# A change to a kernel

A Trainium2 kernel in raw Bass. Each change is traced through the code before it is run; then its result is given, and at the end why.

## The kernel

This version passes the check below. Parts that the changes do not touch are left out, as marked.

~~~python
from contextlib import ExitStack
import concourse.bass as bass
from concourse import mybir
F32 = mybir.dt.float32
BF16 = mybir.dt.bfloat16
U32 = mybir.dt.uint32
ALU = mybir.AluOpType
ACT = mybir.ActivationFunctionType
AX = mybir.AxisListType
P = 128
EPS = 1e-5
def build_layer(nc, xT, x, Wq, Wdown, bdown, Wup, Wout, biases, w_router, W1, b1, W2, out,
                x1_dram, score_dram, chosen_dram, proc_dram):
    N, D = out.shape
    H, DH = 16, D // 16
    L = Wdown.shape[1]
    F = W1.shape[1]
    S = 1024
    B = N // S
    TB = S // P
    K = S // 2
    SB_ = K // P
    KD = D // P
    FT = F // P
    PAIRS = H * H * DH
    ZROW = B * K
    TILES = B * TB
    QH_POOL = 9
    PG_POOL = 9
    SCALE = float(DH) ** -0.5
    with ExitStack() as ctx:
        def sb(name, shape, dt=F32):
            return ctx.enter_context(nc.sbuf_tensor(name, shape, dt))
        def ps(name):
            return ctx.enter_context(nc.psum_tensor(name, [P, 512], F32))
        def sem(name):
            return ctx.enter_context(nc.semaphore(name))
# ... lines 38 to 53 left out
        after = sb("after", [P, P])
# ... lines 55 to 82 left out
        rank_f = sb("rank_f", [P, TB])
        rank_u = sb("rank_u", [P, TB], U32)
        chosen = sb("chosen", [P, TB])
        route_f = sb("route_f", [P, TB])
        route = [sb(f"route{i}", [P, TB], U32) for i in range(3)]
        gate_exp = sb("gate_exp", [P, TB])
        gate = [sb(f"gate{i}", [P, TB]) for i in range(3)]
        slot_base = sb("slot_base", [P, 1])
        x1_batch = sb("x1_batch", [P, TB, D])
        chosen_x = sb("chosen_x", [P, SB_, D])
# ... lines 93 to 104 left out
        psQ, psKV, psO, psW, psF0, psF1, psP, psR = [ps(n) for n in
            ("psQ", "psKV", "psO", "psW", "psF0", "psF1", "psP", "psR")]
# ... lines 107 to 111 left out
        score_stored, row_loaded, batch_loaded = sem("score_stored"), sem("row_loaded"), sem("batch_loaded")
        chosen_scattered, chosen_loaded = sem("chosen_scattered"), sem("chosen_loaded")
        zero_stored = sem("zero_stored")
        proc_stored = [sem(f"proc_stored{i}") for i in range(2)]
        x1_back_loaded = [sem(f"x1_back_loaded{i}") for i in range(2)]
        out_stored = [sem(f"out_stored{i}") for i in range(2)]
        upd_gathered = [sem(f"upd_gathered{i}") for i in range(2)]
        passed = {"DVE": sem("dve_passed"), "Pool": sem("pool_passed"), "SP": sem("sp_passed")}
# ... lines 120 to 123 left out
        qk_pool, qk_dve, logits_ready = sem("qk_pool"), sem("qk_dve"), sem("logits_ready")
        max_ready, exp_ready = sem("max_ready"), sem("exp_ready")
        inv_ready, probs_ready = sem("inv_ready"), sem("probs_ready")
        pv_pool, pv_dve, oT_made, oT_copied = sem("pv_pool"), sem("pv_dve"), sem("oT_made"), sem("oT_copied")
# ... lines 128 to 130 left out
        gated_ready, z_ready, zstats_ready = sem("gated_ready"), sem("z_ready"), sem("zstats_ready")
        zmv_ready, zvar_ready, zrstd_ready = sem("zmv_ready"), sem("zvar_ready"), sem("zrstd_ready")
        out_ready = sem("out_ready")
        score_kept, compared, ranked = sem("score_kept"), sem("compared"), sem("ranked")
        rank_added = sem("rank_added")
        rank_step, routed, shifted_route, gate_exped = sem("rank_step"), sem("routed"), sem("shifted_route"), sem("gate_exped")
        chosenT_made, chosenT_copied = sem("chosenT_made"), sem("chosenT_copied")
        hid_made, hid_ready, proc_made, proc_ready = sem("hid_made"), sem("hid_ready"), sem("proc_made"), sem("proc_ready")
        def wait(eng, s, value):
            if not (isinstance(value, int) and value <= 0):
                eng.wait_ge(s, value)
        def wait_alone(eng, s, value):
            wait(eng, s, value)
            if not isinstance(value, int):
                eng.sem_inc(passed[eng.engine.name], 1)
        N_PROJ, N_REST = 5, 6
        N_ZERO = 1 + 2 * B * K // S
        QK, SM, PV, OUT, NORM = 1, 2, 3, 4, 5
        LAST = 3 * TB
        FIRST = 4
        def has(T, lag):
            return not isinstance(T, int) or 0 <= T - lag < TILES
        def batch(b, lag):
            return not isinstance(b, int) or 0 <= b - lag < B
        def program(eng, step):
            for b in range(FIRST):
                for t in range(TB):
                    step(b, t)
            with eng.Fori(FIRST, B) as b:
                for t in range(TB):
                    step(b, t)
            for b in range(B, B + 4):
                for t in range(TB):
                    step(b, t)
        def hidden_tiles(t):
            return (2 * t - 2, 2 * t - 1) if 1 <= t <= 4 else ()
        def slot_tiles(t):
            return {5: (0,), 6: (1,), 7: (2, 3)}.get(t, ())
        block = ctx.enter_context(nc.Block())
        @block.sync
        def _(sp):
            def load_xT(T, t):
                wait_alone(sp, lat_made, T - 3)
                wait_alone(sp, q_made, T - 3)
                sp.dma_start(xT_sb[:, t % 4, :, :], xT[bass.ds(T * P, P), :].rearrange("k (a n) -> k a n", a=KD)
                             ).then_inc(xT_loaded[t % 4], 16)
            sp.dma_start(wdown_sb[:], Wdown.rearrange("(a k) n -> k a n", a=KD)).then_inc(proj_loaded, 16)
            load_xT(0, 0)
            sp.dma_start(bdown_sb[:], bdown).then_inc(proj_loaded, 16)
            sp.dma_start(wq_sb[:], Wq.rearrange("(a k) n -> k a n", a=KD)).then_inc(proj_loaded, 16)
            sp.dma_start(bias_sb[:], biases).then_inc(proj_loaded, 16)
            sp.dma_start(wup_sb[:], Wup).then_inc(proj_loaded, 16)
# ... lines 183 to 195 left out
            def step(b, t):
                T = b * TB + t
                if has(T, 0):
                    load_xT(T + 2, t + 2)
                if has(T, OUT - 1):
                    i = T - OUT + 1
                    c = (t - OUT + 1) % 4
                    wait_alone(sp, resid_ready, i - 3)
                    sp.dma_start(x_sb[:, c, :], x[bass.ds(i * P, P), :]).then_inc(x_loaded[c], 16)
                if has(T, LAST):
                    f = T - LAST
                    wait_alone(sp, z_ready, f - 1)
                    sp.dma_start(x1_back[:, t % 2, :], x1_dram[bass.ds(f * P, P), :]
                                 ).then_inc(x1_back_loaded[t % 2], 16)
                if has(T, LAST + 2):
                    f = T - LAST - 2
                    wait_alone(sp, out_ready, f + 1)
                    sp.dma_start(out[bass.ds(f * P, P), :], out_sb[:, t % 2, :]).then_inc(out_stored[t % 2], 16)
                if has(T, NORM):
                    i = T - NORM
                    c = (t - NORM) % 4
                    wait_alone(sp, x1_ready, i + 1)
                    sp.dma_start(x1_dram[bass.ds(i * P, P), :], x1_sb[:, c, :]).then_inc(x1_stored[c], 16)
                if batch(b, 1) and t == 4:
                    wait_alone(sp, score_kept, b)
                    sp.dma_start(score_dram.rearrange("a (t p) -> (a p) t", p=P), score_old[:],
                                 allow_slow_non_contiguous=True).then_inc(score_stored, 16)
                    wait_alone(sp, score_stored, 16 * b)
                    wait_alone(sp, compared, TB * (b - 1))
                    sp.dma_start(score_row[:], score_dram.broadcast_to([P, S])).then_inc(row_loaded, 16)
                if batch(b, 1) and t == 5:
                    for c in range(4):
                        wait_alone(sp, x1_stored[c], 16 * TB // 4 * b)
                    wait_alone(sp, chosen_scattered, 16 * TB * (b - 1))
                    sp.dma_start(x1_batch[:], x1_dram[bass.ds((b - 1) * S, S), :].rearrange("(n p) d -> p n d", p=P)
                                 ).then_inc(batch_loaded, 16)
                if batch(b, 2) and t == 0:
                    wait_alone(sp, chosen_scattered, 16 * TB * (b - 1))
                    wait_alone(sp, chosenT_made, KD * (b - 2))
                    sp.dma_start(chosen_x[:], chosen_dram.rearrange("(s p) d -> p s d", p=P)
                                 ).then_inc(chosen_loaded, 16)
                if batch(b, 2):
                    if t == 5 and isinstance(b, int) and b == 2:
                        sp.wait_ge(zero_stored, 16 * N_ZERO)
                    for s in slot_tiles(t):
                        n = (b - 2) * SB_ + s
                        wait_alone(sp, proc_ready, n + 1)
                        sp.dma_start(proc_dram[bass.ds(n * P, P), :], proc_sb[:, s % 2, :]
                                     ).then_inc(proc_stored[s % 2], 16)
                if isinstance(b, int) and b == 0 and t == 0:
                    sp.wait_ge(dve_consts, 1)
                    sp.dma_start(proc_dram[ZROW:ZROW + 1, :], zero_rows[0:1, 0:D]).then_inc(zero_stored, 16)
                    rows = S // 2
                    for n in range(B * K // rows):
                        sp.dma_start(proc_dram[n * rows:(n + 1) * rows, :].rearrange("(p a) d -> p (a d)", p=P),
                                     zero_rows[:]).then_inc(zero_stored, 16)
            program(sp, step)
            for c in range(2):
                sp.wait_ge(out_stored[c], 16 * TILES // 2)
                sp.wait_ge(proc_stored[c], 16 * B * SB_ // 2)
                sp.wait_ge(xT_loaded[c], 16 * (TILES // 4 + 1))
            for c in range(4):
                sp.wait_ge(x1_stored[c], 16 * TILES // 4)
        @block.tensor
        def _(pe):
            def bias_rows(acc, n):
                pe.matmul(acc[:, 0:D], ones_parts[:], bias_parts[:, n * D:(n + 1) * D], start=True, stop=False)
            def step(b, t):
                T = b * TB + t
# ... lines 265 to 291 left out
                if has(T, 0):
                    wait(pe, lat_copied, T + 1)
                    pe.matmul(psKV[:], latT_sb[:], wup_sb[:], start=True, stop=True).then_inc(kv_made, 1)
                if batch(b, 2) and t == 1:
                    wait(pe, chosen_loaded, 16 * (b - 1))
                    wait(pe, hid_ready, (b - 2) * FT)
                    for a in range(KD):
                        for s in range(SB_):
                            mm = pe.transpose(psF[a][:, s * P:(s + 1) * P], chosen_x[:, s, a * P:(a + 1) * P], ident[:])
                        mm.then_inc(chosenT_made, 1)
                if batch(b, 2):
                    for f in hidden_tiles(t):
                        n = (b - 2) * FT + f
                        wait(pe, hid_ready, n - 1)
                        if f < 2:
                            wait(pe, chosenT_copied, KD * (b - 1))
                        for a in range(KD):
                            mm = pe.matmul(psF[f % 2][:], w1_sb[:, a, f * P:(f + 1) * P], chosenT[:, a, :],
                                           start=(a == 0), stop=(a == KD - 1))
                        mm.then_inc(hid_made, 1)
                    for s in slot_tiles(t):
                        n = (b - 2) * SB_ + s
                        wait(pe, hid_ready, (b - 1) * FT)
                        wait(pe, proc_ready, n)
                        bias_rows(psP, 2)
                        for f in range(FT):
                            mm = pe.matmul(psP[:, 0:D], hidT[:, f, s * P:(s + 1) * P], w2_sb[:, f, :],
                                           start=False, stop=(f == FT - 1))
                        mm.then_inc(proc_made, 1)
                if has(T, PV):
                    i = T - PV
                    u = (t - PV) % 2
                    wait(pe, oT_copied, i)
                    for a in range(KD):
                        for n, g in enumerate([*range(PG_POOL, H), *range(PG_POOL)]):
                            if a == 0 and n == 0:
                                wait(pe, pv_dve, i + 1)
                            if a == 0 and g == 0:
                                wait(pe, pv_pool, i + 1)
                            mm = pe.matmul(psO[:, a * P:(a + 1) * P],
                                           pv_prod[:, u, g * D + a * P:g * D + (a + 1) * P], ident[:],
                                           start=(n == 0), stop=(n == H - 1), is_transpose=True)
                    mm.then_inc(oT_made, 1)
                if batch(b, 1) and t in (4, 5):
                    for j in range(4 * t - 16, 4 * t - 12):
                        wait(pe, compared, TB * (b - 1) + j + 1)
                        if j == 0:
                            wait(pe, ranked, b - 1)
                        for n in range(TB):
                            mm = pe.matmul(psR[:, n:n + 1], beats[:, j % 2, n * P:(n + 1) * P], ones_col[:],
                                           start=(j == 0 and n == 0), stop=False, skip_group_check=True)
                        mm = pe.matmul(psR[:, j:j + 1], ties[:, j % 2, :], ones_col[:],
                                       start=False, stop=(j == TB - 1), skip_group_check=True)
                        mm.then_inc(rank_added, 1)
            pe.wait_ge(proj_loaded, 16 * N_PROJ)
            pe.wait_ge(consts_ready, 1)
# ... lines 348 to 350 left out
        def _(act):
            def step(b, t):
                T = b * TB + t
                if has(T, 0):
                    wait(act, lat_made, T + 1)
                    wait(act, kv_made, T)
                    nc.scalar.activation(latT_sb[0:L, :], psKV[0:L, 0:P], ACT.Identity, bias=bdown_sb[:]
                                         ).then_inc(lat_copied, 1)
                    wait(act, q_made, T + 1)
                    wait(act, qk_dve, T - 1)
                    wait(act, qk_pool, T - 1)
                    nc.scalar.activation(q_sb[:, t % 2, :], psQ[:, 0:D], ACT.Copy, scale=SCALE).then_inc(q_copied, 1)
                    wait(act, kv_made, T + 1)
                    wait(act, pv_dve, T - 3)
                    wait(act, pv_pool, T - 3)
                    nc.scalar.activation(kv_sb[:, t % 4, :], psKV[:], ACT.Copy).then_inc(kv_copied, 1)
                if batch(b, 1) and t == 5:
                    wait(act, score_kept, b)
                    wait(act, routed, b - 1)
                    nc.scalar.activation(gate_exp[:], score_old[:], ACT.Exp, scale=-1.0).then_inc(gate_exped, 1)
                if has(T, SM):
                    i = T - SM
                    wait(act, max_ready, i + 1)
                    wait(act, probs_ready, i)
                    for h in range(H):
                        e = nc.scalar.activation(expo[:, h * H:(h + 1) * H], logits[:, h * H:(h + 1) * H], ACT.Exp,
                                                 bias=neg_max[:, h:h + 1], accum_out=row_sum[:, h:h + 1])
                    e.then_inc(exp_ready, 1)
                if has(T, LAST):
                    f = T - LAST
                    wait(act, upd_gathered[t % 2], 16 * ((b - 3) * (TB // 2) + t // 2 + 1))
                    wait(act, shifted_route, 2 * (b - 1))
                    wait(act, z_ready, f)
                    nc.scalar.activation(upd_gated[:], upd[:, t % 2, :], ACT.Copy, scale=gate[2][:, t:t + 1]
                                         ).then_inc(gated_ready, 1)
                if batch(b, 2):
                    if t == 1:
                        for a in range(KD):
                            wait(act, chosenT_made, KD * (b - 2) + a + 1)
                            wait(act, hid_made, (b - 2) * FT)
                            nc.scalar.activation(chosenT[:, a, :], psF[a][:], ACT.Copy).then_inc(chosenT_copied, 1)
                    for f in hidden_tiles(t):
                        wait(act, hid_made, (b - 2) * FT + f + 1)
                        wait(act, proc_made, (b - 2) * SB_)
                        nc.scalar.activation(hidT[:, f, :], psF[f % 2][:], ACT.Gelu_apprx_tanh,
                                             bias=b1_sb[:, f:f + 1]).then_inc(hid_ready, 1)
                    for s in slot_tiles(t):
                        wait(act, proc_made, (b - 2) * SB_ + s + 1)
                        wait(act, proc_stored[s % 2], 16 * ((b - 2) * (SB_ // 2) + s // 2))
                        nc.scalar.activation(proc_sb[:, s % 2, :], psP[:, 0:D], ACT.Copy).then_inc(proc_ready, 1)
                if has(T, PV):
                    i = T - PV
                    wait(act, oT_made, i + 1)
                    wait(act, attn_made, i)
                    nc.scalar.activation(oT_sb[:], psO[:, 0:D].rearrange("p (a n) -> p a n", a=KD), ACT.Copy
                                         ).then_inc(oT_copied, 1)
            act.wait_ge(proj_loaded, 16 * N_PROJ)
            program(act, step)
        def heads(ap, h0, h1):
            return ap.rearrange("p (h d) -> p h d", h=H)[:, h0:h1, :].unsqueeze(2).broadcast_to([P, h1 - h0, H, DH])
        def qk_products(eng, t, h0, h1):
            u = t % 2
            keys = kv_sb[:, t % 4, :].rearrange("p (g e) -> p g e", g=H)[:, :, 0:DH]
            return eng.tensor_tensor(
                qk_prod[:, u, h0 * H * DH:h1 * H * DH].rearrange("p (h g d) -> p h g d", h=h1 - h0, g=H),
                heads(q_sb[:, u, :], h0, h1), keys.unsqueeze(1).broadcast_to([P, h1 - h0, H, DH]), ALU.mult)
        def pv_products(eng, t, g0, g1):
            u = t % 2
            weight = probs[:, u, :].rearrange("p (h g) -> p g h", h=H)[:, g0:g1, :]
            values = kv_sb[:, t % 4, :].rearrange("p (g e) -> p g e", g=H)[:, g0:g1, DH:2 * DH]
            return eng.tensor_tensor(
                pv_prod[:, u, g0 * H * DH:g1 * H * DH].rearrange("p (g h d) -> p g h d", g=g1 - g0, h=H),
                weight.unsqueeze(3).broadcast_to([P, g1 - g0, H, DH]),
                values.unsqueeze(2).broadcast_to([P, g1 - g0, H, DH]), ALU.mult)
        @block.gpsimd
        def _(pool):
# ... lines 427 to 437 left out
            def step(b, t):
                T = b * TB + t
                if has(T, PV):
                    i = T - PV
                    wait(pool, probs_ready, i + 1)
                    wait(pool, oT_made, i - 1)
                    pv_products(pool, t - PV, 0, PG_POOL).then_inc(pv_pool, 1)
                if has(T, LAST):
                    f = T - LAST
                    if t == 0:
                        for c in range(2):
                            wait(pool, proc_stored[c], (b - 2) * (16 * SB_ // 2))
                        wait(pool, zero_stored, 16 * N_ZERO)
                        wait(pool, shifted_route, 2 * (b - 1))
                    wait_alone(pool, gated_ready, f - 1)
                    pool.indirect_dma_start(upd[:, t % 2, :], None, proc_dram,
                                            bass.IndirectOffsetOnAxis(route[2][:, t:t + 1], 0)
                                            ).then_inc(upd_gathered[t % 2], 16)
                if has(T, QK):
                    i = T - QK
                    wait(pool, q_copied, i + 1)
                    wait(pool, kv_copied, i + 1)
                    wait(pool, logits_ready, 2 * (i - 1))
                    qk_products(pool, t - QK, 0, QH_POOL).then_inc(qk_pool, 1)
                if has(T, OUT):
                    i = T - OUT
                    wait(pool, var_ready, i + 1)
                    wait(pool, x1_ready, i)
                    pool.tensor_tensor(rstd[:], var_eps[:], minus_half[:], ALU.pow).then_inc(rstd_ready, 1)
                if has(T, LAST + 1):
                    f = T - LAST - 1
                    c = (t - 1) % 2
                    wait(pool, zvar_ready, f + 1)
                    wait(pool, out_ready, f - 1)
                    pool.tensor_tensor(z_rstd[:, c:c + 1], z_var_eps[:, c:c + 1], minus_half[:], ALU.pow
                                       ).then_inc(zrstd_ready, 1)
                if batch(b, 1) and t in (6, 7):
                    if t == 6:
                        wait(pool, routed, b)
                        wait(pool, batch_loaded, 16 * b)
                        wait_alone(pool, chosen_loaded, 16 * (b - 1))
                    for n in range(4 * t - 24, 4 * t - 20):
                        pool.indirect_dma_start(chosen_dram, bass.IndirectOffsetOnAxis(rank_u[:, n:n + 1], 0),
                                                x1_batch[:, n, :], None, bounds_check=K - 1, oob_is_err=False
                                                ).then_inc(chosen_scattered, 16)
            program(pool, step)
        @block.vector
        def _(dve):
# ... lines 486 to 500 left out
            dve.wait_ge(consts_ready, 1)
            def reduce_logits(u, h0, h1):
                return dve.tensor_reduce(
                    logits[:, h0 * H:h1 * H],
                    qk_prod[:, u, h0 * H * DH:h1 * H * DH].rearrange("p (n d) -> p n d", d=DH), AX.X, ALU.add)
            def step(b, t):
                T = b * TB + t
                if t == 0 and (batch(b, 2) or batch(b, 3)):
                    wait(dve, gated_ready, (b - 3) * TB)
                    for c in range(2):
                        wait(dve, upd_gathered[c], (b - 3) * (16 * TB // 2))
                    if batch(b, 3):
                        dve.tensor_copy(route[2][:], route[1][:])
                        dve.tensor_copy(gate[2][:], gate[1][:]).then_inc(shifted_route, 1)
                    else:
                        dve.memset(route[2][:], 0)
                        dve.memset(gate[2][:], 0.0).then_inc(shifted_route, 1)
                    if batch(b, 2):
                        dve.wait_ge(shifted_route, 2 * b - 3)
                        dve.tensor_copy(route[1][:], route[0][:])
                        dve.tensor_copy(gate[1][:], gate[0][:]).then_inc(shifted_route, 1)
                    else:
                        dve.wait_ge(shifted_route, 2 * b - 3)
                        dve.memset(gate[1][:], 0.0).then_inc(shifted_route, 1)
                if t == 0 and batch(b, 2) and batch(b, 1):
                    dve.tensor_scalar(slot_base[:], slot_base[:], float(K), None, ALU.add)
                if has(T, NORM):
                    i = T - NORM
                    c = (t - NORM) % 4
# ... lines 530 to 533 left out
                    dve.tensor_scalar(x1_sb[:, c, :], resid[:], mean_var[:, 0:1], rstd[:, 0:1],
                                      ALU.subtract, ALU.mult).then_inc(x1_ready, 1)
                if has(T, LAST + 2):
                    f = T - LAST - 2
                    wait(dve, zrstd_ready, f + 1)
                    wait(dve, out_stored[t % 2], 16 * ((b - 3) * (TB // 2) + (t - 2) // 2))
                    dve.tensor_scalar(out_sb[:, t % 2, :], z_sb[:, t % 2, :], z_mean_var[:, t % 2, 0:1],
                                      z_rstd[:, t % 2:t % 2 + 1], ALU.subtract, ALU.mult).then_inc(out_ready, 1)
                if has(T, NORM):
                    wait(dve, x1_ready, i + 1)
# ... lines 544 to 550 left out
                if batch(b, 1) and t == 4:
                    wait(dve, score_ready, TB * b)
                    wait(dve, score_stored, 16 * (b - 1))
                    wait(dve, gate_exped, b - 1)
                    wait(dve, compared, TB * (b - 1))
                    dve.tensor_copy(score_old[:], score_new[:]).then_inc(score_kept, 1)
                if has(T, SM):
                    i = T - SM
                    wait(dve, exp_ready, i)
                    wait(dve, qk_dve, i + 1)
                    reduce_logits((t - SM) % 2, QH_POOL, H).then_inc(logits_ready, 1)
                    wait(dve, qk_pool, i + 1)
                    reduce_logits((t - SM) % 2, 0, QH_POOL).then_inc(logits_ready, 1)
                    wait(dve, logits_ready, 2 * (i + 1))
                    dve.tensor_reduce(neg_max[:], logits[:].rearrange("p (h g) -> p h g", h=H), AX.X, ALU.max,
                                      negate=True).then_inc(max_ready, 1)
                if has(T, OUT):
# ... lines 568 to 571 left out
                    wait(dve, x1_ready, i)
                    dve.tensor_tensor(resid[:], psW[:, 0:D], x_sb[:, c, :], ALU.add).then_inc(resid_ready, 1)
                if has(T, PV):
                    i = T - PV
                    wait(dve, probs_ready, i + 1)
                    wait(dve, oT_made, i - 1)
                    pv_products(dve, t - PV, PG_POOL, H).then_inc(pv_dve, 1)
                if has(T, OUT):
                    i = T - OUT
                    wait(dve, resid_ready, i + 1)
                    dve.bn_stats(stats[:], resid[:]).then_inc(stats_ready, 1)
                if has(T, QK):
                    i = T - QK
                    wait(dve, q_copied, i + 1)
                    wait(dve, kv_copied, i + 1)
                    wait(dve, logits_ready, 2 * (i - 1))
                    qk_products(dve, t - QK, QH_POOL, H).then_inc(qk_dve, 1)
                if has(T, OUT):
                    i = T - OUT
                    wait_alone(dve, stats_ready, i + 1)
                    dve.bn_aggr(mean_var[:], stats[:]).then_inc(mv_ready, 1)
                if has(T, LAST):
                    f = T - LAST
                    u = t % 2
                    wait(dve, gated_ready, f + 1)
                    wait(dve, x1_back_loaded[u], 16 * ((b - 3) * (TB // 2) + t // 2 + 1))
                    wait(dve, out_ready, f - 1)
                    dve.scalar_tensor_tensor(out=z_sb[:, u, :], in0=x1_back[:, u, :], scalar=2.0, in1=upd_gated[:],
                                             op0=ALU.mult, op1=ALU.add).then_inc(z_ready, 1)
                if has(T, OUT):
                    wait(dve, mv_ready, T - OUT + 1)
                    dve.tensor_scalar(var_eps[:], mean_var[:, 1:2], EPS, None, ALU.add).then_inc(var_ready, 1)
                if has(T, LAST):
                    wait(dve, z_ready, f + 1)
# ... lines 606 to 610 left out
                    wait(dve, zrstd_ready, f - 1)
                    dve.tensor_scalar(z_var_eps[:, u:u + 1], z_mean_var[:, u, 1:2], EPS, None, ALU.add
                                      ).then_inc(zvar_ready, 1)
                if batch(b, 1) and t in (4, 5):
                    if t == 4:
                        wait(dve, row_loaded, 16 * b)
                    for j in range(4 * t - 16, 4 * t - 12):
                        own = score_old[:, j:j + 1]
                        wait(dve, rank_added, TB * (b - 1) + j - 1)
                        dve.tensor_scalar(beats[:, j % 2, 0:(j + 1) * P], score_row[:, 0:(j + 1) * P], own, None,
                                          ALU.is_lt)
# ... lines 622 to 624 left out
                        dve.scalar_tensor_tensor(out=ties[:, j % 2, :], in0=score_row[:, j * P:(j + 1) * P], scalar=own,
                                                 in1=after[:], op0=ALU.is_equal, op1=ALU.mult).then_inc(compared, 1)
                if has(T, SM):
                    i = T - SM
                    wait(dve, exp_ready, i + 1)
                    dve.reciprocal(row_inv[:], row_sum[:]).then_inc(inv_ready, 1)
                    wait(dve, inv_ready, i + 1)
                    wait(dve, pv_pool, i - 1)
                    wait(dve, pv_dve, i - 1)
                    dve.tensor_tensor(probs[:, (t - SM) % 2, :].rearrange("p (h g) -> p h g", h=H),
                                      expo[:].rearrange("p (h g) -> p h g", h=H),
                                      row_inv[:].unsqueeze(2).broadcast_to([P, H, H]), ALU.mult
                                      ).then_inc(probs_ready, 1)
                if batch(b, 1) and t == 5:
                    r = 5 * (b - 1)
                    wait(dve, rank_added, TB * b)
                    wait(dve, chosen_scattered, 16 * TB * (b - 1))
                    dve.tensor_copy(rank_f[:], psR[:, 0:TB]).then_inc(ranked, 1)
                    wait(dve, ranked, b)
                    dve.tensor_copy(rank_u[:], rank_f[:])
                    dve.tensor_scalar(chosen[:], rank_f[:], float(K), None, ALU.is_lt)
                    dve.tensor_scalar(route_f[:], rank_f[:], slot_base[:], None, ALU.add).then_inc(rank_step, 1)
                    wait(dve, rank_step, r + 1)
                    dve.tensor_tensor(route_f[:], route_f[:], chosen[:], ALU.mult).then_inc(rank_step, 1)
                    wait(dve, gate_exped, b)
                    dve.tensor_scalar(gate_exp[:], gate_exp[:], 1.0, None, ALU.add).then_inc(rank_step, 1)
                    wait(dve, rank_step, r + 2)
                    dve.tensor_scalar(route[0][:], route_f[:], float(ZROW), None, ALU.add).then_inc(rank_step, 1)
                    wait(dve, rank_step, r + 3)
                    dve.reciprocal(gate[0][:], gate_exp[:]).then_inc(rank_step, 1)
                    wait(dve, rank_step, r + 5)
                    dve.tensor_copy(chosen[:], rank_f[:]).then_inc(routed, 1)
            program(dve, step)
_WEIGHTS = ["Wq", "Wdown", "bdown", "Wup", "Wout", "biases", "w_router", "W1", "b1", "W2"]
def kernel(L0_attn_x, L0_attn_Wq, L0_attn_bq, L0_attn_Wdown, L0_attn_bdown, L0_attn_Wup, L0_attn_bup, L0_attn_Wout,
           L0_attn_bout, L0_ffn_w_router, L0_ffn_W1, L0_ffn_b1, L0_ffn_W2, L0_ffn_b2):
    import numpy as np
    import concourse.bacc as bacc
    from concourse.bass_utils import run_bass_kernel_spmd
    Bn, Sn, Dn = L0_attn_x.shape
    x = np.asarray(L0_attn_x).reshape(Bn * Sn, Dn)
    xT = x.reshape(Bn * Sn // P, P, Dn // P, P).transpose(0, 3, 2, 1).reshape(Bn * Sn, Dn)
    pad = np.zeros((2 * P, Dn), x.dtype)
    arrays = {
        "xT": np.ascontiguousarray(np.concatenate([xT, pad])), "x": np.ascontiguousarray(np.concatenate([x, pad])),
        "Wq": L0_attn_Wq, "Wdown": L0_attn_Wdown,
        "biases": np.concatenate([np.asarray(v) for v in (L0_attn_bq, L0_attn_bout, L0_ffn_b2)])[None, :],
        "bdown": np.asarray(L0_attn_bdown)[:, None],
        "Wup": np.concatenate([np.asarray(L0_attn_Wup), np.asarray(L0_attn_bup)[None, :]]),
        "Wout": L0_attn_Wout, "w_router": np.asarray(L0_ffn_w_router)[None, :],
        "W1": L0_ffn_W1, "b1": np.asarray(L0_ffn_b1).reshape(-1, P).T, "W2": L0_ffn_W2,
    }
    arrays = {k: np.ascontiguousarray(v) for k, v in arrays.items()}
    nc = bacc.Bacc("TRN2", target_bir_lowering=False, num_devices=1)
    ap = {k: nc.dram_tensor(k, v.shape, mybir.dt.from_np(v.dtype), kind="ExternalInput").ap()
          for k, v in arrays.items()}
    out = nc.dram_tensor("out", (Bn * Sn, Dn), F32, kind="ExternalOutput").ap()
    x1_dram = nc.dram_tensor("x1_dram", (Bn * Sn, Dn), F32, kind="Internal").ap()
    score_dram = nc.dram_tensor("score_dram", (1, Sn), F32, kind="Internal").ap()
    chosen_dram = nc.dram_tensor("chosen_dram", (Sn // 2, Dn), F32, kind="Internal").ap()
    proc_dram = nc.dram_tensor("proc_dram", (Bn * Sn // 2 + 1, Dn), F32, kind="Internal").ap()
    build_layer(nc, ap["xT"], ap["x"], *[ap[k] for k in _WEIGHTS], out, x1_dram, score_dram, chosen_dram, proc_dram)
    r = run_bass_kernel_spmd(nc, [arrays], core_ids=[0])
    return r.results[0]["out"].reshape(Bn, Sn, Dn)
~~~

## The check

Each version is built for the chip and then run in the instruction-level simulator with its race detector on. The run must end, and the outputs must be finite and agree with the reference within bounds. A version can fail by a data race, a semaphore race, a deadlock, NaN or inf, wrong values, a read of memory that it has not written, or a refusal by the build. The simulator fills memory that was never written with NaN and refuses most reads of bytes that still belong to an earlier tile. The race detector takes semaphore waits and drains, with what follows from them, as order. Queue order serves between TensorE's matmuls and transposes, except in the row-tile case below; on another engine it does not order a compute instruction's write after an earlier compute instruction's read, whatever the distance. It also counts as data races, when nothing orders them, two engines on one PSUM bank and 32-partition quadrant, reads included; two matmuls from different row tiles of one tiling mode into one bank and quadrant; and two Pool instructions in which different Q7 cores both read or both write the same 16 partitions, the cores being counted from each operand's start partition. A wait on an engine's compute instruction covers its earlier compute instructions. Most reads of SBUF or PSUM bytes last written under another tensor's name are refused, padding included.

## Change 1, to the kernel above

~~~diff
--- before.py
+++ after.py
@@ -25,8 +25,8 @@
     PAIRS = H * H * DH
     ZROW = B * K
     TILES = B * TB
-    QH_POOL = 9
-    PG_POOL = 9
+    QH_POOL = (10, 7, 7, 8, 10, 10, 10, 10)
+    PG_POOL = (10, 8, 8, 8, 10, 11, 11, 11)
     SCALE = float(DH) ** -0.5
     with ExitStack() as ctx:
         def sb(name, shape, dt=F32):
@@ -146,8 +146,8 @@
         N_PROJ, N_REST = 5, 6
         N_ZERO = 1 + 2 * B * K // S
         QK, SM, PV, OUT, NORM = 1, 2, 3, 4, 5
-        LAST = 3 * TB
-        FIRST = 4
+        LAST = 4 * TB
+        FIRST = 5
         def has(T, lag):
             return not isinstance(T, int) or 0 <= T - lag < TILES
         def batch(b, lag):
@@ -159,13 +159,17 @@
             with eng.Fori(FIRST, B) as b:
                 for t in range(TB):
                     step(b, t)
-            for b in range(B, B + 4):
+            for b in range(B, B + 5):
                 for t in range(TB):
                     step(b, t)
         def hidden_tiles(t):
-            return (2 * t - 2, 2 * t - 1) if 1 <= t <= 4 else ()
+            return {6: (2, (0, 1)), 7: (2, (2, 3)), 0: (3, (4, 5)), 1: (3, (6, 7))}.get(t, (2, ()))
         def slot_tiles(t):
-            return {5: (0,), 6: (1,), 7: (2, 3)}.get(t, ())
+            return (t - 2,) if 2 <= t <= 5 else ()
+        def compared_tiles(t):
+            return (2 * t - 8, 2 * t - 7) if t >= 4 else ()
+        def scattered_tiles(t):
+            return {1: (0, 1, 2), 2: (3, 4, 5), 3: (6, 7)}.get(t, ())
         block = ctx.enter_context(nc.Block())
         @block.sync
         def _(sp):
@@ -223,22 +227,22 @@
                     wait_alone(sp, score_stored, 16 * b)
                     wait_alone(sp, compared, TB * (b - 1))
                     sp.dma_start(score_row[:], score_dram.broadcast_to([P, S])).then_inc(row_loaded, 16)
+                if batch(b, 2) and t == 4:
+                    wait_alone(sp, chosen_scattered, 16 * TB * (b - 1))
+                    wait_alone(sp, chosenT_made, KD * (b - 2))
+                    sp.dma_start(chosen_x[:], chosen_dram.rearrange("(s p) d -> p s d", p=P)
+                                 ).then_inc(chosen_loaded, 16)
                 if batch(b, 1) and t == 5:
                     for c in range(4):
                         wait_alone(sp, x1_stored[c], 16 * TB // 4 * b)
                     wait_alone(sp, chosen_scattered, 16 * TB * (b - 1))
                     sp.dma_start(x1_batch[:], x1_dram[bass.ds((b - 1) * S, S), :].rearrange("(n p) d -> p n d", p=P)
                                  ).then_inc(batch_loaded, 16)
-                if batch(b, 2) and t == 0:
-                    wait_alone(sp, chosen_scattered, 16 * TB * (b - 1))
-                    wait_alone(sp, chosenT_made, KD * (b - 2))
-                    sp.dma_start(chosen_x[:], chosen_dram.rearrange("(s p) d -> p s d", p=P)
-                                 ).then_inc(chosen_loaded, 16)
-                if batch(b, 2):
-                    if t == 5 and isinstance(b, int) and b == 2:
+                if batch(b, 3):
+                    if t == 2 and isinstance(b, int) and b == 3:
                         sp.wait_ge(zero_stored, 16 * N_ZERO)
                     for s in slot_tiles(t):
-                        n = (b - 2) * SB_ + s
+                        n = (b - 3) * SB_ + s
                         wait_alone(sp, proc_ready, n + 1)
                         sp.dma_start(proc_dram[bass.ds(n * P, P), :], proc_sb[:, s % 2, :]
                                      ).then_inc(proc_stored[s % 2], 16)
@@ -292,26 +296,28 @@
                 if has(T, 0):
                     wait(pe, lat_copied, T + 1)
                     pe.matmul(psKV[:], latT_sb[:], wup_sb[:], start=True, stop=True).then_inc(kv_made, 1)
-                if batch(b, 2) and t == 1:
+                if batch(b, 2) and t == 5:
                     wait(pe, chosen_loaded, 16 * (b - 1))
                     wait(pe, hid_ready, (b - 2) * FT)
                     for a in range(KD):
                         for s in range(SB_):
                             mm = pe.transpose(psF[a][:, s * P:(s + 1) * P], chosen_x[:, s, a * P:(a + 1) * P], ident[:])
                         mm.then_inc(chosenT_made, 1)
-                if batch(b, 2):
-                    for f in hidden_tiles(t):
-                        n = (b - 2) * FT + f
+                lag, hidden = hidden_tiles(t)
+                if batch(b, lag):
+                    for f in hidden:
+                        n = (b - lag) * FT + f
                         wait(pe, hid_ready, n - 1)
                         if f < 2:
-                            wait(pe, chosenT_copied, KD * (b - 1))
+                            wait(pe, chosenT_copied, KD * (b - lag + 1))
                         for a in range(KD):
                             mm = pe.matmul(psF[f % 2][:], w1_sb[:, a, f * P:(f + 1) * P], chosenT[:, a, :],
                                            start=(a == 0), stop=(a == KD - 1))
                         mm.then_inc(hid_made, 1)
+                if batch(b, 3):
                     for s in slot_tiles(t):
-                        n = (b - 2) * SB_ + s
-                        wait(pe, hid_ready, (b - 1) * FT)
+                        n = (b - 3) * SB_ + s
+                        wait(pe, hid_ready, (b - 2) * FT)
                         wait(pe, proc_ready, n)
                         bias_rows(psP, 2)
                         for f in range(FT):
@@ -323,7 +329,7 @@
                     u = (t - PV) % 2
                     wait(pe, oT_copied, i)
                     for a in range(KD):
-                        for n, g in enumerate([*range(PG_POOL, H), *range(PG_POOL)]):
+                        for n, g in enumerate([*range(PG_POOL[t], H), *range(PG_POOL[t])]):
                             if a == 0 and n == 0:
                                 wait(pe, pv_dve, i + 1)
                             if a == 0 and g == 0:
@@ -332,8 +338,8 @@
                                            pv_prod[:, u, g * D + a * P:g * D + (a + 1) * P], ident[:],
                                            start=(n == 0), stop=(n == H - 1), is_transpose=True)
                     mm.then_inc(oT_made, 1)
-                if batch(b, 1) and t in (4, 5):
-                    for j in range(4 * t - 16, 4 * t - 12):
+                if batch(b, 1) and t >= 4:
+                    for j in compared_tiles(t):
                         wait(pe, compared, TB * (b - 1) + j + 1)
                         if j == 0:
                             wait(pe, ranked, b - 1)
@@ -378,25 +384,28 @@
                     e.then_inc(exp_ready, 1)
                 if has(T, LAST):
                     f = T - LAST
-                    wait(act, upd_gathered[t % 2], 16 * ((b - 3) * (TB // 2) + t // 2 + 1))
-                    wait(act, shifted_route, 2 * (b - 1))
+                    wait(act, upd_gathered[t % 2], 16 * ((b - 4) * (TB // 2) + t // 2 + 1))
+                    wait(act, shifted_route, 2 * (b - 2))
                     wait(act, z_ready, f)
                     nc.scalar.activation(upd_gated[:], upd[:, t % 2, :], ACT.Copy, scale=gate[2][:, t:t + 1]
                                          ).then_inc(gated_ready, 1)
                 if batch(b, 2):
-                    if t == 1:
+                    if t == 5:
                         for a in range(KD):
                             wait(act, chosenT_made, KD * (b - 2) + a + 1)
                             wait(act, hid_made, (b - 2) * FT)
                             nc.scalar.activation(chosenT[:, a, :], psF[a][:], ACT.Copy).then_inc(chosenT_copied, 1)
-                    for f in hidden_tiles(t):
-                        wait(act, hid_made, (b - 2) * FT + f + 1)
-                        wait(act, proc_made, (b - 2) * SB_)
+                lag, hidden = hidden_tiles(t)
+                if batch(b, lag):
+                    for f in hidden:
+                        wait(act, hid_made, (b - lag) * FT + f + 1)
+                        wait(act, proc_made, (b - lag) * SB_)
                         nc.scalar.activation(hidT[:, f, :], psF[f % 2][:], ACT.Gelu_apprx_tanh,
                                              bias=b1_sb[:, f:f + 1]).then_inc(hid_ready, 1)
+                if batch(b, 3):
                     for s in slot_tiles(t):
-                        wait(act, proc_made, (b - 2) * SB_ + s + 1)
-                        wait(act, proc_stored[s % 2], 16 * ((b - 2) * (SB_ // 2) + s // 2))
+                        wait(act, proc_made, (b - 3) * SB_ + s + 1)
+                        wait(act, proc_stored[s % 2], 16 * ((b - 3) * (SB_ // 2) + s // 2))
                         nc.scalar.activation(proc_sb[:, s % 2, :], psP[:, 0:D], ACT.Copy).then_inc(proc_ready, 1)
                 if has(T, PV):
                     i = T - PV
@@ -441,14 +450,14 @@
                     i = T - PV
                     wait(pool, probs_ready, i + 1)
                     wait(pool, oT_made, i - 1)
-                    pv_products(pool, t - PV, 0, PG_POOL).then_inc(pv_pool, 1)
+                    pv_products(pool, t - PV, 0, PG_POOL[t]).then_inc(pv_pool, 1)
                 if has(T, LAST):
                     f = T - LAST
                     if t == 0:
                         for c in range(2):
-                            wait(pool, proc_stored[c], (b - 2) * (16 * SB_ // 2))
+                            wait(pool, proc_stored[c], (b - 3) * (16 * SB_ // 2))
                         wait(pool, zero_stored, 16 * N_ZERO)
-                        wait(pool, shifted_route, 2 * (b - 1))
+                        wait(pool, shifted_route, 2 * (b - 2))
                     wait_alone(pool, gated_ready, f - 1)
                     pool.indirect_dma_start(upd[:, t % 2, :], None, proc_dram,
                                             bass.IndirectOffsetOnAxis(route[2][:, t:t + 1], 0)
@@ -458,7 +467,7 @@
                     wait(pool, q_copied, i + 1)
                     wait(pool, kv_copied, i + 1)
                     wait(pool, logits_ready, 2 * (i - 1))
-                    qk_products(pool, t - QK, 0, QH_POOL).then_inc(qk_pool, 1)
+                    qk_products(pool, t - QK, 0, QH_POOL[t]).then_inc(qk_pool, 1)
                 if has(T, OUT):
                     i = T - OUT
                     wait(pool, var_ready, i + 1)
@@ -471,12 +480,12 @@
                     wait(pool, out_ready, f - 1)
                     pool.tensor_tensor(z_rstd[:, c:c + 1], z_var_eps[:, c:c + 1], minus_half[:], ALU.pow
                                        ).then_inc(zrstd_ready, 1)
-                if batch(b, 1) and t in (6, 7):
-                    if t == 6:
-                        wait(pool, routed, b)
-                        wait(pool, batch_loaded, 16 * b)
-                        wait_alone(pool, chosen_loaded, 16 * (b - 1))
-                    for n in range(4 * t - 24, 4 * t - 20):
+                if batch(b, 2) and scattered_tiles(t):
+                    if t == 1:
+                        wait(pool, routed, b - 1)
+                        wait(pool, batch_loaded, 16 * (b - 1))
+                        wait_alone(pool, chosen_loaded, 16 * (b - 2))
+                    for n in scattered_tiles(t):
                         pool.indirect_dma_start(chosen_dram, bass.IndirectOffsetOnAxis(rank_u[:, n:n + 1], 0),
                                                 x1_batch[:, n, :], None, bounds_check=K - 1, oob_is_err=False
                                                 ).then_inc(chosen_scattered, 16)
@@ -505,25 +514,42 @@
                     qk_prod[:, u, h0 * H * DH:h1 * H * DH].rearrange("p (n d) -> p n d", d=DH), AX.X, ALU.add)
             def step(b, t):
                 T = b * TB + t
-                if t == 0 and (batch(b, 2) or batch(b, 3)):
-                    wait(dve, gated_ready, (b - 3) * TB)
+                if t == 0 and (batch(b, 3) or batch(b, 4)):
+                    wait(dve, gated_ready, (b - 4) * TB)
                     for c in range(2):
-                        wait(dve, upd_gathered[c], (b - 3) * (16 * TB // 2))
-                    if batch(b, 3):
+                        wait(dve, upd_gathered[c], (b - 4) * (16 * TB // 2))
+                    if batch(b, 4):
                         dve.tensor_copy(route[2][:], route[1][:])
                         dve.tensor_copy(gate[2][:], gate[1][:]).then_inc(shifted_route, 1)
                     else:
                         dve.memset(route[2][:], 0)
                         dve.memset(gate[2][:], 0.0).then_inc(shifted_route, 1)
-                    if batch(b, 2):
-                        dve.wait_ge(shifted_route, 2 * b - 3)
+                    wait(dve, shifted_route, 2 * b - 5)
+                    if batch(b, 3):
                         dve.tensor_copy(route[1][:], route[0][:])
                         dve.tensor_copy(gate[1][:], gate[0][:]).then_inc(shifted_route, 1)
                     else:
-                        dve.wait_ge(shifted_route, 2 * b - 3)
                         dve.memset(gate[1][:], 0.0).then_inc(shifted_route, 1)
-                if t == 0 and batch(b, 2) and batch(b, 1):
-                    dve.tensor_scalar(slot_base[:], slot_base[:], float(K), None, ALU.add)
+                if batch(b, 2) and t == 0:
+                    r = 5 * (b - 2)
+                    wait(dve, rank_added, TB * (b - 1))
+                    wait(dve, chosen_scattered, 16 * TB * (b - 2))
+                    wait(dve, shifted_route, 2 * (b - 2))
+                    dve.tensor_copy(rank_f[:], psR[:, 0:TB]).then_inc(ranked, 1)
+                    wait(dve, ranked, b - 1)
+                    dve.tensor_copy(rank_u[:], rank_f[:])
+                    dve.tensor_scalar(chosen[:], rank_f[:], float(K), None, ALU.is_lt)
+                    dve.tensor_scalar(route_f[:], rank_f[:], slot_base[:], None, ALU.add).then_inc(rank_step, 1)
+                    wait(dve, rank_step, r + 1)
+                    dve.tensor_tensor(route_f[:], route_f[:], chosen[:], ALU.mult).then_inc(rank_step, 1)
+                    wait(dve, gate_exped, b - 1)
+                    dve.tensor_scalar(gate_exp[:], gate_exp[:], 1.0, None, ALU.add).then_inc(rank_step, 1)
+                    wait(dve, rank_step, r + 2)
+                    dve.tensor_scalar(route[0][:], route_f[:], float(ZROW), None, ALU.add).then_inc(rank_step, 1)
+                    wait(dve, rank_step, r + 3)
+                    dve.reciprocal(gate[0][:], gate_exp[:]).then_inc(rank_step, 1)
+                    wait(dve, rank_step, r + 5)
+                    dve.tensor_scalar(slot_base[:], slot_base[:], float(K), None, ALU.add).then_inc(routed, 1)
                 if has(T, NORM):
                     i = T - NORM
                     c = (t - NORM) % 4
@@ -536,7 +562,7 @@
                 if has(T, LAST + 2):
                     f = T - LAST - 2
                     wait(dve, zrstd_ready, f + 1)
-                    wait(dve, out_stored[t % 2], 16 * ((b - 3) * (TB // 2) + (t - 2) // 2))
+                    wait(dve, out_stored[t % 2], 16 * ((b - 4) * (TB // 2) + (t - 2) // 2))
                     dve.tensor_scalar(out_sb[:, t % 2, :], z_sb[:, t % 2, :], z_mean_var[:, t % 2, 0:1],
                                       z_rstd[:, t % 2:t % 2 + 1], ALU.subtract, ALU.mult).then_inc(out_ready, 1)
                 if has(T, NORM):
@@ -558,9 +584,9 @@
                     i = T - SM
                     wait(dve, exp_ready, i)
                     wait(dve, qk_dve, i + 1)
-                    reduce_logits((t - SM) % 2, QH_POOL, H).then_inc(logits_ready, 1)
+                    reduce_logits((t - SM) % 2, QH_POOL[t - 1], H).then_inc(logits_ready, 1)
                     wait(dve, qk_pool, i + 1)
-                    reduce_logits((t - SM) % 2, 0, QH_POOL).then_inc(logits_ready, 1)
+                    reduce_logits((t - SM) % 2, 0, QH_POOL[t - 1]).then_inc(logits_ready, 1)
                     wait(dve, logits_ready, 2 * (i + 1))
                     dve.tensor_reduce(neg_max[:], logits[:].rearrange("p (h g) -> p h g", h=H), AX.X, ALU.max,
                                       negate=True).then_inc(max_ready, 1)
@@ -575,7 +601,7 @@
                     i = T - PV
                     wait(dve, probs_ready, i + 1)
                     wait(dve, oT_made, i - 1)
-                    pv_products(dve, t - PV, PG_POOL, H).then_inc(pv_dve, 1)
+                    pv_products(dve, t - PV, PG_POOL[t], H).then_inc(pv_dve, 1)
                 if has(T, OUT):
                     i = T - OUT
                     wait(dve, resid_ready, i + 1)
@@ -585,7 +611,7 @@
                     wait(dve, q_copied, i + 1)
                     wait(dve, kv_copied, i + 1)
                     wait(dve, logits_ready, 2 * (i - 1))
-                    qk_products(dve, t - QK, QH_POOL, H).then_inc(qk_dve, 1)
+                    qk_products(dve, t - QK, QH_POOL[t], H).then_inc(qk_dve, 1)
                 if has(T, OUT):
                     i = T - OUT
                     wait_alone(dve, stats_ready, i + 1)
@@ -594,7 +620,7 @@
                     f = T - LAST
                     u = t % 2
                     wait(dve, gated_ready, f + 1)
-                    wait(dve, x1_back_loaded[u], 16 * ((b - 3) * (TB // 2) + t // 2 + 1))
+                    wait(dve, x1_back_loaded[u], 16 * ((b - 4) * (TB // 2) + t // 2 + 1))
                     wait(dve, out_ready, f - 1)
                     dve.scalar_tensor_tensor(out=z_sb[:, u, :], in0=x1_back[:, u, :], scalar=2.0, in1=upd_gated[:],
                                              op0=ALU.mult, op1=ALU.add).then_inc(z_ready, 1)
@@ -611,10 +637,10 @@
                     wait(dve, zrstd_ready, f - 1)
                     dve.tensor_scalar(z_var_eps[:, u:u + 1], z_mean_var[:, u, 1:2], EPS, None, ALU.add
                                       ).then_inc(zvar_ready, 1)
-                if batch(b, 1) and t in (4, 5):
+                if batch(b, 1) and t >= 4:
                     if t == 4:
                         wait(dve, row_loaded, 16 * b)
-                    for j in range(4 * t - 16, 4 * t - 12):
+                    for j in compared_tiles(t):
                         own = score_old[:, j:j + 1]
                         wait(dve, rank_added, TB * (b - 1) + j - 1)
                         dve.tensor_scalar(beats[:, j % 2, 0:(j + 1) * P], score_row[:, 0:(j + 1) * P], own, None,
@@ -635,25 +661,6 @@
                                       expo[:].rearrange("p (h g) -> p h g", h=H),
                                       row_inv[:].unsqueeze(2).broadcast_to([P, H, H]), ALU.mult
                                       ).then_inc(probs_ready, 1)
-                if batch(b, 1) and t == 5:
-                    r = 5 * (b - 1)
-                    wait(dve, rank_added, TB * b)
-                    wait(dve, chosen_scattered, 16 * TB * (b - 1))
-                    dve.tensor_copy(rank_f[:], psR[:, 0:TB]).then_inc(ranked, 1)
-                    wait(dve, ranked, b)
-                    dve.tensor_copy(rank_u[:], rank_f[:])
-                    dve.tensor_scalar(chosen[:], rank_f[:], float(K), None, ALU.is_lt)
-                    dve.tensor_scalar(route_f[:], rank_f[:], slot_base[:], None, ALU.add).then_inc(rank_step, 1)
-                    wait(dve, rank_step, r + 1)
-                    dve.tensor_tensor(route_f[:], route_f[:], chosen[:], ALU.mult).then_inc(rank_step, 1)
-                    wait(dve, gate_exped, b)
-                    dve.tensor_scalar(gate_exp[:], gate_exp[:], 1.0, None, ALU.add).then_inc(rank_step, 1)
-                    wait(dve, rank_step, r + 2)
-                    dve.tensor_scalar(route[0][:], route_f[:], float(ZROW), None, ALU.add).then_inc(rank_step, 1)
-                    wait(dve, rank_step, r + 3)
-                    dve.reciprocal(gate[0][:], gate_exp[:]).then_inc(rank_step, 1)
-                    wait(dve, rank_step, r + 5)
-                    dve.tensor_copy(chosen[:], rank_f[:]).then_inc(routed, 1)
             program(dve, step)
 _WEIGHTS = ["Wq", "Wdown", "bdown", "Wup", "Wout", "biases", "w_router", "W1", "b1", "W2"]
 def kernel(L0_attn_x, L0_attn_Wq, L0_attn_bq, L0_attn_Wdown, L0_attn_bdown, L0_attn_Wup, L0_attn_bup, L0_attn_Wout,
~~~

### Trace

1. Hunks in order.
- `QH_POOL`, `PG_POOL` become 8-tuples indexed by step: the head splits of `qk_prod` and `pv_prod`.
- `LAST` 24→32, `FIRST` 4→5, tail `B + 5`.
- `hidden_tiles` returns a lag and tiles; `slot_tiles`, `compared_tiles`, `scattered_tiles` spread work.
- SP: the `chosen_x` load moves to t==4; proc stores go to lag 3.
- PE: transposes into psF at t==5, hidden tiles at lag 2/3, slots at lag 3, ranks over t 4..7.
- Act: counts of `upd_gathered`, `shifted_route`, `hid_made`, `proc_made` and `proc_stored` are re-lagged.
- Pool: gather waits are re-lagged; scatters move to lag 2, t 1..3.
- DVE: the shift goes to lags 3/4; the rank/route block moves to (b,0) at lag 2, and its end now updates `slot_base` and increments `routed`.

2. Do the splits agree? For tile T-1, both `qk_products` at step t use `QH_POOL[t]`. Its reduces run at step t+1 with `QH_POOL[t - 1]`, the same entry; t=0 reads index -1, which is entry 7. For PV, Pool, DVE and PE all use `PG_POOL[t]` in one step. At t=1, PE waits `pv_dve` for g=8..15 and `pv_pool` at g=0. Every entry lies in 7..11, so each side is nonempty and in range.

3. Can a moving boundary expose a cross-engine write? Slot u of `qk_prod` is rewritten after `logits_ready >= 2*(i-1)`, which is both reduces of tile i-2; DVE issued those after waiting `qk_dve` and `qk_pool`. Slot u of `pv_prod` is rewritten after `oT_made >= i-1`, and PE had waited for both producers. Whichever engine owned the bytes before, the new writer is ordered behind it.

4. Shift block, by count. b=3: memsets of route[2] and gate[2] give `shifted_route` 1; the wait 2·3-5=1 passes; route[1]←route[0] gives 2. b=4: 3, wait 3, then 4. After step b the value is 2(b-2), which Act and Pool wait for. Last shift: b=B+3 takes `batch(b,4)` and the gate[1] memset.
A batch β routed at b=β+2 enters route[1] at β+3 and route[2] at β+4, the lag of `LAST`.

5. Does route[2]←route[1] see the previous step's route[1]? The Trainium skill (the Vector engine page) warns that the per-op drain does not make a same-engine read after a write safe. At b=4, the route block of b=3 had waited `shifted_route >= 2`. For b≥5, `wait(dve, gated_ready, (b - 4) * TB)` needs Act's last gate of step b-1, issued after Act waited `shifted_route >= 2*(b-3)`. At b=B+3 the route block of B+2 is absent, yet this path through Act still orders it. Old readers of route[2] are covered by `upd_gathered[c] >= 64(b-4)`.

6. Route block at b=2: r=0; waits are rank_added 8, chosen_scattered 0, shifted_route 0, ranked 1. The `rank_step` increments 1..5 are route_f add, mult, gate_exp add, route[0], reciprocal. Waits 1, 2, 3 cover RAW on route_f, chosen and gate_exp. At b=3, r=5, and `shifted_route >= 2` puts overwriting route[0] and gate[0] behind their copies. `rank_u` is written without its own increment, but `routed` comes later on DVE and Pool waits for it. Its overwrite waits for all previous scatters.

7. `slot_base`: batch 0 used the initial value at the old b=1 and batch 1 used +K. Now b=2 uses the initial value, then adds K: same values. Is the add visible to next step's route_f read, when DVE never waits on `routed`? `wait(dve, chosen_scattered, 16 * TB * (b - 2))` requires the scatters of step b-1, which Pool issued after `wait(pool, routed, b - 1)`, meaning b-2 there. That is exactly the previous add. The in-place write follows `rank_step >= r+1`, so its earlier reader is closed. The initialisation itself sits in lines left out.

8. psR: PE starts the next batch at (b,4) with `ranked >= b-1`, incremented at DVE (b,0). DVE reads after `rank_added >= 8(b-1)`, so the bank is never shared in time. Compared tiles: j=2 at t=5 waits rank_added 8(b-1)+1, PE's j=0 at t=4. All eight are covered over t=4..7. Lines 622 to 624 are left out.
`gate_exp`: Act at (b,5) waits `routed >= b-1`, raised at (b,0); DVE at (b+1,0) waits `gate_exped >= b`. `score_old` is overwritten after gate_exped b-1, compared 8(b-1) and score_stored.

9. Scatter and loads. `x1_batch` for batch b-1 loads at (b,5) after chosen_scattered 128(b-1), reached by (b,3). Pool at (b+1,1) waits batch_loaded 16b and chosen_loaded 16(b-1), the latter loaded at (b,4). At (b,4) SP waits for 128(b-1) scatter increments, full totals; later scatters need a `batch_loaded` that SP has yet to issue, so no other increment can meet that value. 3+3+2 covers all eight tiles.

10. FFN pipeline. Transposes at (b,5) wait hid_ready (b-2)FT; the last hidden tiles of batch b-3 ran at (b,1). chosenT is overwritten after hid_made (b-2)FT. Hidden 0,1 at t=6 wait chosenT_copied KD(b-1); the lag-3 tiles 4..7 at t=0,1 follow hid_ready n-1, freeing their psF bank. Does writing hidT for the next batch meet slot readers? Act waits `proc_made >= (b-lag)*SB_`; at (b,6) that is batches through b-3, whose slots ran at (b,2..5). Slots wait hid_ready (b-2)FT. Order is closed.

11. proc_dram: the first store, b=3 t=2, waits zero_stored. Pool at (b,0) waits proc_stored[c] ≥ 32(b-3), batches through b-4, precisely the gathered batch. Stores of batch b-3 run meanwhile but write other rows; the gather reads its own batch's rows or ZROW. Each store on a semaphore follows Act's wait on the preceding one, so its increments are serial. Final totals are still 32B.

12. Is a circular wait possible? DVE (b,0) needs PE (b-1,7) ranks, which need DVE (b-1,7) compares, pv products and Act's step 7, none needing DVE (b,0). Pool (b,1) needs DVE (b,0). SP (b,4) needs Pool (b,3); the row load precedes the new chosen_x wait, so DVE's t=4 compares are fed first. PE (b,5) needs SP (b,4). All point backwards.

13. Ends: the highest step is 8B-1+34 = 8(B+4)+1, inside the tail. In the loop b starts at 5, so b-4≥1. out_stored for f=8(b-4)+t-2 is f//2, matching. The loop assumes B≥6; B is not printed. x1_back reads x1_dram rows whose stores SP waited for earlier.

14. Weighing: no fault found. The riskiest access is the route block's read of `slot_base` with no direct wait, closed by `wait(dve, chosen_scattered, 16 * TB * (b - 2))` through Pool's `routed` wait. What remains is the value of B and the left-out lines. The forecast is a pass.

Verdict before the run: it passes the check (chance of passing: 90 in 100).

### Result

The version passed the check.

## Why change 1 passed

A near version failed with a data race:

~~~text
RaceCondition: Single-core race (core 0)
READ(route2) without proper synchronization with prior op WRITE(route2) which is DVE instruction #508, but this READ is only synchronized with DVE instructions through #507.
Prior Instruction I-8906 : DVE TensorCopy out=[dt.uint32@route2_set:[[8, 128], [1, 8]]] in=[dt.uint32@route1_set:[[8, 128], [1, 8]]] 
Current Instruction I-6981 :  PL DMACopy out=[dt.float32@upd_set:[[512, 128], [1, 256]]] in=[dt.float32@proc_dram_set:[[256, 4097], [1, 256]], dt.uint32@route2_set:[[8, 128], [1, 1]], R[Pool_last_index_6979]] queue=qPoolDynamic mode=Copy oob_is_err=True cce_op=AluOpType.bypass single_packet=False ant_dge_precooked=False  update:S[upd_gathered0]+=16
~~~

From that version to this one:

~~~diff
--- before.py
+++ after.py
@@ -386,5 +386,5 @@
                     f = T - LAST
                     wait(act, upd_gathered[t % 2], 16 * ((b - 4) * (TB // 2) + t // 2 + 1))
-                    wait(act, shifted_route, 2 * (b - 3))
+                    wait(act, shifted_route, 2 * (b - 2))
                     wait(act, z_ready, f)
                     nc.scalar.activation(upd_gated[:], upd[:, t % 2, :], ACT.Copy, scale=gate[2][:, t:t + 1]
@@ -458,5 +458,5 @@
                             wait(pool, proc_stored[c], (b - 3) * (16 * SB_ // 2))
                         wait(pool, zero_stored, 16 * N_ZERO)
-                        wait(pool, shifted_route, 2 * (b - 3))
+                        wait(pool, shifted_route, 2 * (b - 2))
                     wait_alone(pool, gated_ready, f - 1)
                     pool.indirect_dma_start(upd[:, t % 2, :], None, proc_dram,
~~~

Delaying the gather by one batch moves the shift block: it now first runs at b=3, where the memsets of route[2] and gate[2] bring `shifted_route` to 1 and the copies into route[1] and gate[1] bring it to 2. At b=4 `dve.tensor_copy(route[2][:], route[1][:])` carries no increment of its own; the gate[2] copy after it gives 3, the gate[1] copy 4. So after step b the value is 2(b-2). `wait(pool, shifted_route, 2 * (b - 2))` asks for 4 before the first gather reads route[2], and a wait on DVE covers its earlier copies. Act's matching wait guards gate[2].

The near version waited `2 * (b - 3)`, which is 2 at b=4 and was already met by step 3. The message fits: the write is DVE #508, a TensorCopy from route1 to route2, and the PL DMACopy into upd is synchronised only through #507. The message names neither b nor the gate[2] pair; that Act's `2 * (b - 3)` would race too follows from the code only for the steps after b=B, since up to then `wait(act, max_ready, i + 1)` at t=0 already covers the gate[2] copy, and was not shown by that run.

The old kernel first shifted at b=2, so `2 * (b - 1)` was its full count. The deciding rule, that engines are ordered only by semaphore waits and drains, with what follows from them, is the check's; the Trainium skill's overview says that engines synchronise only through semaphores.

On a chip. No chip run of this version is shown, and a pass in the simulator leaves that open.

The trace in hindsight. Step 4 decided it: it counts `shifted_route` at 2 after b=3 and 4 after b=4, and ties 2(b-2) to the Act and Pool waits, exactly what the near version lacked. Step 13 left B open; the 4097 rows of proc_dram in the message equal B*K + 1 with K=512, so B is 8 and the loop from 5 is nonempty. The pass settles, for the simulator, the doubts over the `slot_base` initialisation (step 7) and lines 622 to 624 (step 8), both in left-out lines. The final ranking put `slot_base` first, although the near failure lay at route[2], which step 4 had already closed.

To carry over. When a pipeline stage moves by one batch, recount each semaphore from its first increment and check that every consumer's wait reaches the increment made after the current step's copy, not the previous step's.
